# A change to a kernel

A Trainium2 kernel in raw Bass. Each change is traced through the code before it is run; then its result is given, and at the end why.

## The inputs

From the reference program:

~~~python
kernel_name = 'mk_xattn_ffn_d2_seqx_r4_78aa73'
~~~

The reference program's inputs, by name, type and shape:

~~~text
x: float32 [8, 512, 256]
ctx_512: float32 [8, 512, 128]
L0_xattn_Wq: float32 [256, 256]
L0_xattn_bq: float32 [256]
L0_xattn_Wk: float32 [128, 256]
L0_xattn_bk: float32 [256]
L0_xattn_Wv: float32 [128, 256]
L0_xattn_bv: float32 [256]
L0_xattn_Wo: float32 [256, 256]
L0_xattn_bo: float32 [256]
L0_ffn_router_w: float32 [256, 8]
L0_ffn_router_b: float32 [8]
L0_ffn_w1: float32 [8, 256, 1024]
L0_ffn_b1: float32 [8, 1024]
L0_ffn_w2: float32 [8, 1024, 256]
L0_ffn_b2: float32 [8, 256]
L1_xattn_Wq: float32 [256, 256]
L1_xattn_Wkv: float32 [512, 128]
L1_xattn_Wo: float32 [256, 256]
L1_ffn_w_gate: float32 [704, 256]
L1_ffn_w_up: float32 [704, 256]
L1_ffn_w_down: float32 [256, 704]
~~~

## The kernel

This version passes the check below. Parts that the changes do not touch are left out, as marked.

~~~python
from contextlib import ExitStack
import concourse.bass as bass
from concourse import mybir
F32 = mybir.dt.float32
F32R = mybir.dt.float32r
I32 = mybir.dt.int32
U32 = mybir.dt.uint32
ALU = mybir.AluOpType
ACT = mybir.ActivationFunctionType
AX_X = mybir.AxisListType.X
P = 128
B, S, D, C = 8, 512, 256, 128
# ... lines 13 to 27 left out
    def __init__(self, eng, sem, count=0):
        self.eng, self.sem, self.count = eng, sem, count
# ... lines 30 to 33 left out
def reached(eng, sem, value):
    if not isinstance(value, int) or value > 0:
        eng.wait_ge(sem, value)
# ... lines 37 to 40 left out
        def sem(name):
            return ctx.enter_context(nc.semaphore(f"{name}_{tag}"))
# ... lines 43 to 164 left out
def maxima_of(g):
    return [(g, 2 * pl + half, t) for pl in range(HG // 2) for t in range(TB) for half in range(2)]
# ... lines 167 to 189 left out
    def __init__(self, slots, after=None, first=False, last=False):
# ... lines 191 to 208 left out
def plus(before, n, times=1):
    return {k: before[k] + n[k] * times for k in n}
def attention(nc, x_sb, ident, shift, rstd, ctxT, w, tag, background=()):
# ... lines 212 to 215 left out
    with ExitStack() as ctx:
        def sb(name, shape, dt=F32):
            return ctx.enter_context(nc.sbuf_tensor(f"{name}_{tag}", shape, dt))
        def sem(name):
            return ctx.enter_context(nc.semaphore(f"{name}_{tag}"))
# ... lines 221 to 284 left out
        def _(sp):
            def load_context(b):
                sp.dma_start(c_raw[:, :], ctxT[bass.ds(b, 1)].rearrange("a p s -> p (a s)")).then_inc(c_load, 16)
            def spread(b, name):
                parts = (q_hi, q_hi, q_lo) if name == "Q" else (k_hi, k_lo, k_hi)
                for part, src in enumerate(parts):
                    for m in range(KD):
                        dst = rows[name][bass.ds(b, 1), 4 * m:4 * m + 4, :, part * DH:(part + 1) * DH, :]
                        sp.dma_start(dst.rearrange("a q h d s -> (a q h) d s"),
                                     src[:, m, :].bitcast(F32)).then_inc(spread_out[name], 16)
            def stack(b, g):
                for name, dst in (("Q", qs), ("K", ks)):
                    for half in range(2):
                        src = rows[name][bass.ds(b, 1), 2 * g:2 * g + 2, half, :, :]
                        base = HALF_ROWS * half
                        sp.dma_start(dst[base:base + PARTS, 2 * g:2 * g + 2, :].bitcast(F32),
                                     src.rearrange("a q r s -> r (a q) s")).then_inc(stacked[g], 16)
            def max_row(n, g):
                sp.wait_ge(free["dve"], n + 1)
                for half in range(2):
                    row = HALF_ROWS * half + MROW
                    sp.dma_start(qs[row:row + 1, 2 * g:2 * g + 2, :].rearrange("a p (t q) -> a (p t) q", q=P)
                                 .bitcast(F32),
                                 mrow[8 * half:8 * half + 8, :].bitcast(F32)).then_inc(m_landed[g], 16)
# ... lines 309 to 350 left out
        def _(pool):
# ... lines 352 to 365 left out
            def add_output_bias(b):
# ... lines 367 to 369 left out
                xb = x_sb[:, bass.ds(b * TB, TB), :]
# ... lines 371 to 404 left out
        def _(act):
# ... lines 406 to 428 left out
            def normalise(b, t):
                nt = b * TB + t
                nc.scalar.activation(z[:, t, :], x_sb[:, bass.ds(nt, 1), :].rearrange("p a d -> p (a d)"),
                                     ACT.Identity, bias=shift[:, bass.ds(nt, 1)],
                                     scale=rstd[:, bass.ds(nt, 1)]).then_inc(z_ready, 1)
# ... lines 434 to 484 left out
        def _(dve):
# ... lines 486 to 496 left out
            def read(n, name, args, helper, b, groups):
# ... lines 498 to 511 left out
                else:
                    if w.biased:
                        dve.wait_ge(bo_added, b + 1)
                    xt = x_sb[:, bass.ds(b * TB + 2 * args[0], 2), :]
# ... lines 516 to 544 left out
        def _(pe):
# ... lines 546 to 621 left out
            def body(b, tasks, before, first, last):
# ... lines 623 to 636 left out
                for (g, u), slot in tasks.slots:
# ... lines 638 to 645 left out
                    for half in range(2):
                        rows_of = slice(HALF_ROWS * half, HALF_ROWS * half + MROW + 1)
                        done = nc.tensor.matmul(s_bank[u % 2][:, half, :],
# ... lines 649 to 674 left out
I = 704
# ... lines 676 to 711 left out
        def sem(name):
            return ctx.enter_context(nc.semaphore(f"w4_{name}"))
# ... lines 714 to 792 left out
def fp4_network(nc, x_sb, ident, shift, rstd, weights, w_load, out):
    with ExitStack() as ctx:
        def sb(name, shape, dt=F32):
            return ctx.enter_context(nc.sbuf_tensor(f"f4_{name}", shape, dt))
        def sem(name):
            return ctx.enter_context(nc.semaphore(f"f4_{name}"))
# ... lines 799 to 861 left out
        def _(sp):
            with sp.Fori(0, PAIRS) as u:
                sp.wait_ge(x_done, u + 1)
                sp.dma_start(out_t[bass.ds(u * PAIR, PAIR)].rearrange("s p d -> p s d"),
                             x_sb[:, bass.ds(u * PAIR, PAIR), :]).then_inc(stored, 16)
            sp.wait_ge(stored, 16 * PAIRS)
        @block.gpsimd
        def _(pool):
            nc.gpsimd.memset(hq[:, :, I:IK * P], 0.0).then_inc(padded, 1)
            def scale_z(u, r):
                pool.wait_ge(z_rounded, u + 1)
                reached(pool, zT_full, u)
# ... lines 874 to 888 left out
            def scale_h(s):
                def of_tile(u, r):
                    pool.wait_ge(v_ready, u * PAIR + (s + 1))
                    reached(pool, hT_full, u * 2 + (s - 1))
# ... lines 893 to 907 left out
        def _(act):
            def normalise(u, r):
                reached(act, x_steps, u * STEPS)
                for s in range(PAIR):
                    t = u * PAIR + s
                    nc.scalar.activation(z[:, s, :], x_sb[:, bass.ds(t, 1), :].rearrange("p a d -> p (a d)"),
                                         ACT.Identity, bias=shift[:, bass.ds(t, 1)],
                                         scale=rstd[:, bass.ds(t, 1)]).then_inc(z_ready, 1)
            def high_z(u, r):
                act.wait_ge(zT_full, u + 1)
                src = zT_bank[:, 0, :].rearrange("p (k n) -> p k n", k=KD)
                reached(act, zT_lo_ready, u - 1)
                reached(act, first_done, (u - 1) * PAIR)
                nc.scalar.activation(zT_hi[r][:, :, :], src, ACT.Copy).then_inc(zT_read, 1)
                nc.scalar.activation(zT_raw[r][:, :, :], src, ACT.Copy).then_inc(zT_read, 1)
            def silu(s):
                def of_tile(u, r):
                    act.wait_ge(first_done, u * PAIR + (s + 1))
                    reached(act, h_ready, u * PAIR + s)
                    nc.scalar.activation(gated[:, :, :], gate_bank[:, :, 0:HALF], ACT.Silu).then_inc(gated_ready, 1)
                return of_tile
            def high_h(s):
                def of_tile(u, r):
# ... lines 931 to 933 left out
                    reached(act, hT_lo_ready, u * PAIR + (s - 1))
                    reached(act, second_done, u * PAIR + (s - 1))
# ... lines 936 to 940 left out
        def _(dve):
            steps_of = {}
            def x_step(k):
                def of_pair(u, r):
                    if k == 0:
                        dve.wait_ge(z_ready, u * PAIR + PAIR)
                        reached(dve, zq_ready, u)
# ... lines 948 to 952 left out
            def h_step(k):
                def of_pair(u, r):
                    if k == 0:
                        dve.wait_ge(h_ready, u * PAIR + PAIR)
                        reached(dve, hq_ready, (u - 1) * PAIR)
# ... lines 958 to 962 left out
            def product(s):
                def of_tile(u, r):
                    dve.wait_ge(gated_ready, u * PAIR + (s + 1))
                    if s == 0:
                        reached(dve, h_steps, (u - 1) * H_STEPS + FREED)
# ... lines 968 to 970 left out
            def add(u, r):
                dve.wait_ge(second_done, u * PAIR + PAIR)
                xt = x_sb[:, bass.ds(u * PAIR, PAIR), :]
# ... lines 974 to 983 left out
        def _(pe):
# ... lines 985 to 988 left out
            def turn_z(u, r):
                pe.wait_ge(zq_ready, u + 1)
                reached(pe, zT_read, u * 2)
# ... lines 992 to 996 left out
            def first(s):
                def of_tile(u, r):
                    if s == 0:
                        pe.wait_ge(zT_lo_ready, u + 1)
                    reached(pe, h_ready, u * PAIR + s)
# ... lines 1002 to 1010 left out
            def turn_h(s):
                def of_tile(u, r):
                    pe.wait_ge(hq_ready, u * PAIR + (s + 1))
                    reached(pe, hT_read, u * 4 + 2 * s)
# ... lines 1015 to 1019 left out
            def second(s):
                def of_tile(u, r):
                    pe.wait_ge(hT_lo_ready, u * PAIR + (s + 1))
                    if s == 0:
                        reached(pe, x_done, u)
# ... lines 1025 to 1033 left out
E, TOPK, HX = 8, 2, 1024
# ... lines 1035 to 1038 left out
HC = HX // P
HALF_HC = HC // 2
# ... lines 1041 to 1043 left out
def moe_route(nc, x_sb, ident, shift, rstd, route_in, filler_done, z_rows, slot, gates, tile_expert,
              fp4_in, fp4_kept):
    router_w, router_b, before_in, expert_in, tile_in = route_in
    with ExitStack() as ctx:
        def sb(name, shape, dt=F32):
            return ctx.enter_context(nc.sbuf_tensor(f"r_{name}", shape, dt))
        def sem(name):
            return ctx.enter_context(nc.semaphore(f"r_{name}"))
        rw, rb = sb("rw", [P, KD, E]), sb("rb", [P, E])
        before = sb("before", [P, P])
# ... lines 1054 to 1090 left out
        with nc.Block() as block:
# ... lines 1092 to 1154 left out
                                           base[:, :].unsqueeze(1).broadcast_to([P, n, E]), ALU.add))
                chain.then(v.tensor_tensor(place[:, :, :], place[:, :, :],
                                           chosen[:, :, :, :].rearrange("p k t e -> p (k t) e"), ALU.mult))
                chain.then(v.tensor_reduce(slot_f[:, :], place[:, :, :], AX_X, ALU.add))
                v.tensor_copy(slot[:, :], slot_f[:, :])
                chain.then(v.tensor_tensor(past[:, :, :],
                                           tile_id[:, :].unsqueeze(2).broadcast_to([P, SLOT_TILES, E - 1]),
                                           ends[to][:, 0:E - 1].unsqueeze(1).broadcast_to([P, SLOT_TILES, E - 1]),
                                           ALU.is_ge))
                chain.then(v.tensor_reduce(tile_f[:, :], past[:, :, :], AX_X, ALU.add))
                v.tensor_copy(tile_expert[:, :], tile_f[0:1, :])
                dve.wait_ge(gap_exp_ready, 1)
                chain.then(v.tensor_scalar(total_exp[:, :], gap_exp[:, :], 1.0, None, ALU.add))
                chain.then(v.reciprocal(gates[:, 0:NT], total_exp[:, :]))
                v.tensor_tensor(gates[:, NT:2 * NT], gates[:, 0:NT], gap_exp[:, :], ALU.mult)
            @block.scalar
            def _(act):
                for j in range(NT // 2):
                    act.wait_ge(turned, j + 1)
                    reached(act, scored, j - 1)
                    nc.scalar.activation(zT[:, j % 2, :, :, :], zT_bank[j % 2][:, :, :, :],
                                         ACT.Copy).then_inc(zT_ready, 1)
                act.wait_ge(gap_ready, 1)
                nc.scalar.activation(gap_exp[:, :], gap[:, :], ACT.Exp).then_inc(gap_exp_ready, 1)
            @block.tensor
            def _(pe):
                def turn(j):
                    pe.wait_ge(z_ready, 2 * j + 2)
                    reached(pe, zT_ready, j - 1)
                    for t in range(2):
                        for k in range(KD):
                            last = nc.tensor.transpose(zT_bank[j % 2][:, t, k, :], z[:, 2 * j + t, k * P:(k + 1) * P],
                                                       ident)
                    last.then_inc(turned, 1)
                pe.wait_ge(load, 16 * loads)
                turn(0)
                for j in range(NT // 2):
                    if j + 1 < NT // 2:
                        turn(j + 1)
                    pe.wait_ge(zT_ready, j + 1)
                    for t in range(2):
                        for k in range(KD):
                            last = nc.tensor.matmul(logit_bank[:, 2 * j + t, :], zT[:, j % 2, t, k, :], rw[:, k, :],
                                                    start=k == 0, stop=k == KD - 1)
                    last.then_inc(scored, 1)
                pe.wait_ge(ones_ready, 1)
                pe.wait_ge(chosen_ready, 1)
                columns = chosen[:, :, :, :].rearrange("p k t e -> p (k t e)")
                nc.tensor.matmul(rank_bank[:, :, :].rearrange("p c e -> p (c e)"), before[:, :], columns,
                                 start=True, stop=True)
                nc.tensor.matmul(count_bank[:, :, :].rearrange("p c e -> p (c e)"), ones[:, :], columns,
                                 start=True, stop=True).then_inc(ranked, 1)
        def scatter(pool):
            pool.wait_ge(filler_done[0], filler_done[1])
            for c in range(TOPK * NT):
                nc.gpsimd.indirect_dma_start(z_rows, bass.IndirectOffsetOnAxis(ap=slot[:, c:c + 1], axis=0),
                                             z[:, c % NT, :], None).then_inc(scattered, 16)
            pool.wait_ge(scattered, 16 * TOPK * NT)
        fp4_weights(nc, ident, fp4_in, fp4_kept, scatter)
def moe_experts(nc, ident, tile_expert, weights, z_rows, y_rows):
    w1_in, b1_in, w2_in, b2_in = weights
    with ExitStack() as ctx:
        def sb(name, shape, dt=F32):
            return ctx.enter_context(nc.sbuf_tensor(f"e_{name}", shape, dt))
        def sem(name):
            return ctx.enter_context(nc.semaphore(f"e_{name}"))
        def ring(name, shape, dt=F32, n=2):
            return [sb(f"{name}{i}", shape, dt) for i in range(n)]
        w1_raw, w2_raw = ring("w1_raw", [P, KD, HX]), ring("w2_raw", [P, HC, D])
        w1_hi, w1_lo = ring("w1_hi", [P, KD, HX], F32R), ring("w1_lo", [P, KD, HX], F32R)
        w2_hi, w2_lo = ring("w2_hi", [P, HC, D], F32R), ring("w2_lo", [P, HC, D], F32R)
        b1, b2 = ring("b1", [P, HC]), ring("b2", [P, D])
        z = sb("z", [P, ST, D])
        zT_hi, zT_lo = ring("zT_hi", [P, KD, SLOT_TOKENS], F32R), ring("zT_lo", [P, KD, SLOT_TOKENS], F32R)
        h_raw = sb("h_raw", [P, HC, SLOT_TOKENS])
        h_hi, h_lo = sb("h_hi", [P, HC, SLOT_TOKENS], F32R), sb("h_lo", [P, HC, SLOT_TOKENS], F32R)
        y = ring("y", [P, ST, D])
        zT_bank = ctx.enter_context(nc.psum_tensor("e_zT_bank", [P, KD, SLOT_TOKENS], F32))
        h_bank = [ctx.enter_context(nc.psum_tensor(f"e_h_bank{i}", [P, 512], F32)) for i in range(2)]
        y_bank = [[ctx.enter_context(nc.psum_tensor(f"e_y_bank{i}{j}", [P, 512], F32)) for j in range(ST)]
# ... lines 1235 to 1241 stand in the diff
        w2_even, w2_odd = sem("w2_even"), sem("w2_odd")
        z_turned = sem("z_turned")
        z_high, z_split = sem("z_high"), sem("z_split")
        h_full = sem("h_full")
        h_made = sem("h_made")
        h_high, h_split = sem("h_high"), sem("h_split")
        h_used = sem("h_used")
        y_made = sem("y_made")
        y_stored = [sem(f"y_stored{r}") for r in range(2)]
        def h_bank_of(c):
            return h_bank[c % 2][:, 0:SLOT_TOKENS]
        PIECES = 4
        EACH = PIECES // 2
        BEGIN, AHEAD = 3, 2
        K1 = HX // 2
        def pieces(w1, w2, s):
            if s < PIECES:
                return w1[:, s // 2, (s % 2) * K1:(s % 2 + 1) * K1]
            s -= PIECES
            return w2[:, 2 * s:2 * s + 2, :].rearrange("p c d -> p (c d)")
        def over_tiles(eng, body):
            turns = (SLOT_TILES - AHEAD - BEGIN) // 2
            for i in range(BEGIN):
                body(i, i // 2, i % 2, i == 0, False)
            with eng.Fori(0, turns) as j:
                body(j * 2 + BEGIN, j + BEGIN // 2, 1, False, False)
                body(j * 2 + (BEGIN + 1), j + (BEGIN // 2 + 1), 0, False, False)
            for i in range(BEGIN + 2 * turns, SLOT_TILES):
                body(i, i // 2, i % 2, False, i == SLOT_TILES - 1)
        block = ctx.enter_context(nc.Block())
        @block.sync
        def _(sp):
            def expert_of(i):
                return sp.value_load(tile_expert[0:1, bass.ds(i, 1)], min_val=0, max_val=E - 1)
            def load_weights(i, r):
                e = expert_of(i)
                reached(sp, w1_even, (i - 1) * EACH)
                reached(sp, w1_odd, (i - 1) * EACH)
                sp.dma_start(w1_raw[r][:, :, :],
                             w1_in[bass.ds(e, 1)].rearrange("a (k p) n -> p (a k) n", p=P)).then_inc(w1_load[r], 16)
                reached(sp, w2_even, (i - 1) * EACH)
# ... lines 1283 to 1295 stand in the diff
                             .rearrange("(t p) d -> p t d", p=P)).then_inc(z_load, 16)
            def store(i, r):
                sp.wait_ge(y_made, i + 1)
                sp.dma_start(y_rows[bass.ds(i * SLOT_TOKENS, SLOT_TOKENS), :].rearrange("(t p) d -> p t d", p=P),
# ... lines 1300 to 1313 stand in the diff
            load_tokens(1)
            over_tiles(sp, body)
            store(SLOT_TILES - 1, (SLOT_TILES - 1) % 2)
            for r in range(2):
                sp.wait_ge(y_stored[r], 16 * ((SLOT_TILES + 1 - r) // 2))
        @block.gpsimd
        def _(pool):
            def low_odd(i, r, s):
                if s < PIECES:
                    pool.wait_ge(w1_high, i * PIECES + (s + 1))
                    done = w1_odd
                else:
                    if s == PIECES + 1:
                        reached(pool, h_used, (i - 1) * HC)
                    pool.wait_ge(w2_high, i * PIECES + (s - PIECES + 1))
                    done = w2_odd
                nc.gpsimd.tensor_tensor(pieces(w1_lo[r], w2_lo[r], s), pieces(w1_raw[r], w2_raw[r], s),
                                        pieces(w1_hi[r], w2_hi[r], s).bitcast(F32), ALU.subtract).then_inc(done, 1)
            def body(i, half, r, first, last):
                if not last:
                    for s in range(1, 2 * PIECES, 2):
                        low_odd(i + 1, 1 - r, s)
            for s in range(1, 2 * PIECES, 2):
                low_odd(0, 0, s)
            over_tiles(pool, body)
        @block.scalar
        def _(act):
            def high_w(i, half, r, s):
                if s == 0:
                    act.wait_ge(w1_load[r], (half + 1) * 16)
                    reached(act, h_full, (i - 1) * HC)
                elif s == PIECES:
                    act.wait_ge(w2_load[r], (half + 1) * 16)
                    reached(act, h_used, (i - 1) * HC)
                nc.scalar.activation(pieces(w1_hi[r], w2_hi[r], s), pieces(w1_raw[r], w2_raw[r], s),
                                     ACT.Copy).then_inc(w1_high if s < PIECES else w2_high, 1)
            def high_z(i, r):
                act.wait_ge(z_turned, i + 1)
                nc.scalar.activation(zT_hi[r][:, :, :], zT_bank[:, :, :], ACT.Copy).then_inc(z_high, 1)
# ... lines 1353 to 1359 stand in the diff
            def body(i, half, r, first, last):
                for c in range(HC):
                    relu(i, r, c)
                    if not last:
                        if c == 1:
                            high_z(i + 1, 1 - r)
                        high_w(i + 1, half + r, 1 - r, c)
            for s in range(2 * PIECES):
                high_w(0, 0, 0, s)
            high_z(0, 0)
            over_tiles(act, body)
        @block.vector
        def _(dve):
            def low_even(i, r, s):
                if s < PIECES:
                    dve.wait_ge(w1_high, i * PIECES + (s + 1))
                    done = w1_even
                else:
                    if s == PIECES:
                        reached(dve, h_used, (i - 1) * HC)
                    dve.wait_ge(w2_high, i * PIECES + (s - PIECES + 1))
                    done = w2_even
                nc.vector.tensor_tensor(pieces(w1_lo[r], w2_lo[r], s), pieces(w1_raw[r], w2_raw[r], s),
                                        pieces(w1_hi[r], w2_hi[r], s).bitcast(F32), ALU.subtract).then_inc(done, 1)
            def low_z(i, r):
                dve.wait_ge(z_high, i + 1)
                nc.vector.tensor_tensor(zT_lo[r][:, :, :], zT_bank[:, :, :], zT_hi[r][:, :, :].bitcast(F32),
# ... lines 1387 to 1392 stand in the diff
                last.then_inc(y_made, 1)
            def body(i, half, r, first, last):
                for c in range(HC):
                    n = i * HC + c
                    dve.wait_ge(h_made, n + 1)
                    reached(dve, h_used, n - (HC - 1))
                    nc.vector.tensor_copy(h_hi[:, c, :], h_raw[:, c, :]).then_inc(h_high, 1)
                    if not last and c % 2 == 1:
                        low_even(i + 1, 1 - r, c - 1)
                    if not last and c == 2:
                        low_z(i + 1, 1 - r)
                    dve.wait_ge(h_high, n + 1)
                    nc.vector.tensor_tensor(h_lo[:, c, :], h_raw[:, c, :], h_hi[:, c, :].bitcast(F32),
                                            ALU.subtract).then_inc(h_split, 1)
                    if not first and c == LAG:
                        output(i - 1, half - 1 + r, 1 - r)
            for s in range(0, 2 * PIECES, 2):
                low_even(0, 0, s)
            low_z(0, 0)
            over_tiles(dve, body)
            output(SLOT_TILES - 1, (SLOT_TILES - 1) // 2, (SLOT_TILES - 1) % 2)
        @block.tensor
        def _(pe):
            def three(out, hi_w, lo_w, hi_x, lo_x, start, stop):
                nc.tensor.matmul(out, hi_w, hi_x, start=start, stop=False)
                nc.tensor.matmul(out, hi_w, lo_x, start=False, stop=False)
                return nc.tensor.matmul(out, lo_w, hi_x, start=False, stop=stop)
            def turn(i):
                pe.wait_ge(z_load, 16 * (i + 1))
                reached(pe, z_split, i)
                for k in range(KD):
                    for t in range(ST):
                        last = nc.tensor.transpose(zT_bank[:, k, t * P:(t + 1) * P], z[:, t, k * P:(k + 1) * P], ident)
                last.then_inc(z_turned, 1)
            def first_product(i, r, c):
                n = i * HC + c
                if c == 0:
                    pe.wait_ge(w1_even, (i + 1) * EACH)
                    pe.wait_ge(w1_odd, (i + 1) * EACH)
                    pe.wait_ge(z_split, i + 1)
                reached(pe, h_made, n - 1)
                cs = slice(c * P, (c + 1) * P)
                for k in range(KD):
                    last = three(h_bank_of(c), w1_hi[r][:, k, cs], w1_lo[r][:, k, cs], zT_hi[r][:, k, :],
                                 zT_lo[r][:, k, :], k == 0, k == KD - 1)
                last.then_inc(h_full, 1)
            def second_product(i, r, c):
                if c == 0:
                    pe.wait_ge(w2_even, (i + 1) * EACH)
                    pe.wait_ge(w2_odd, (i + 1) * EACH)
                    reached(pe, y_made, i - 1)
                pe.wait_ge(h_split, i * HC + (c + 1))
                for j in range(ST):
                    ts = slice(j * P, (j + 1) * P)
                    last = three(y_bank[r][j][:, 0:D], h_hi[:, c, ts], h_lo[:, c, ts], w2_hi[r][:, c, :],
                                 w2_lo[r][:, c, :], c == 0, c == HC - 1)
                last.then_inc(h_used, 1)
            def body(i, half, r, first, last):
                for c in range(HC):
                    first_product(i, r, c)
                    if not last and c == 0:
                        turn(i + 1)
                    if c >= LAG:
                        second_product(i, r, c - LAG)
                    elif not first:
                        second_product(i - 1, 1 - r, HC - LAG + c)
            turn(0)
            over_tiles(pe, body)
            for c in range(HC - LAG, HC):
                second_product(SLOT_TILES - 1, (SLOT_TILES - 1) % 2, c)
def moe_combine(nc, x_sb, shift, rstd, slot, gates, y_rows, weights):
    RING = 8
    with ExitStack() as ctx:
        got = [ctx.enter_context(nc.sbuf_tensor(f"c_got{i}", [P, D], F32)) for i in range(RING)]
        gathered = [ctx.enter_context(nc.semaphore(f"c_gathered{i}")) for i in range(RING)]
        added = ctx.enter_context(nc.semaphore("c_added"))
        stats = Stats(nc, ctx, "a1", x_sb, shift, rstd)
        weights.stage(ctx)
        order = [k * NT + t for t in range(NT) for k in range(TOPK)]
        with nc.Block() as block:
# ... lines 1473 to 1479 left out
            def _(pool):
                for c, column in enumerate(order):
                    reached(pool, added, c - RING + 1)
                    nc.gpsimd.indirect_dma_start(got[c % RING][:, :], None, y_rows,
                                                 bass.IndirectOffsetOnAxis(ap=slot[:, column:column + 1], axis=0)
                                                 ).then_inc(gathered[c % RING], 16)
            @block.vector
            def _(dve):
                weights.blank(nc.vector)
                weights.split(dve)
                for c, column in enumerate(order):
                    t = c // TOPK
                    dve.wait_ge(gathered[c % RING], 16 * (c // RING + 1))
                    reached(dve, added, c)
# ... lines 1494 to 1500 left out
def cross_attention_blocks(nc, x_in, context_t, wq0, bq0, wk0, bk0, wv0, bv0, wo0, bo0, router_w, router_b,
                           w1, b1, w2, b2, wq1, wk1, wv1, wo1, w_gate, w_up, w_down, identity, before, expert,
# ... lines 1503 to 1506 left out
    with ExitStack() as ctx:
# ... lines 1508 to 1529 left out
        with ExitStack() as layer:
# ... lines 1531 to 1535 left out
            moe_experts(nc, ident, tile_expert, (w1, b1, w2, b2), z_rows, y_rows)
# ... lines 1537 to 1551 left out
def kernel(**inputs):
# ... lines 1553 to 1558 left out
    laid_out = {
# ... lines 1560 to 1566 left out
        "w1": a["L0_ffn_w1"], "b1": a["L0_ffn_b1"].reshape(E, HC, P).transpose(0, 2, 1),
# ... lines 1568 to 1587 left out
~~~

## The check

Each version is built for the chip and then run in the instruction-level simulator with its race detector on. The run must end, and the outputs must be finite and agree with the reference within bounds. A version can fail by a data race, a semaphore race, a deadlock, NaN or inf, wrong values, a read of memory that it has not written, or a refusal by the build. The simulator fills memory that was never written with NaN and refuses most reads of bytes that still belong to an earlier tile.

## Change 1, to the kernel above

~~~diff
--- before.py
+++ after.py
@@ -1235,7 +1235,7 @@
                   for i in range(2)]
         w1_load = [sem(f"w1_load{r}") for r in range(2)]
         w2_load = [sem(f"w2_load{r}") for r in range(2)]
-        b_load = sem("b_load")
+        b1_load, b2_load = sem("b1_load"), sem("b2_load")
         z_load = sem("z_load")
         w1_high, w2_high = sem("w1_high"), sem("w2_high")
         w1_even, w1_odd = sem("w1_even"), sem("w1_odd")
@@ -1283,13 +1283,15 @@
                 reached(sp, w2_odd, (i - 1) * EACH)
                 sp.dma_start(w2_raw[r][:, :, :],
                              w2_in[bass.ds(e, 1)].rearrange("a (c p) d -> p (a c) d", p=P)).then_inc(w2_load[r], 16)
-            def load_biases(i, r):
+            def load_b1(i, r):
                 e = expert_of(i)
-                reached(sp, h_made, (i - 1) * HC + 1)
+                reached(sp, h_made, (i - 1) * HC)
+                sp.dma_start(b1[r][:, :], b1_in[bass.ds(e, 1)].rearrange("a p c -> p (a c)")).then_inc(b1_load, 16)
+            def load_b2(i, r):
+                e = expert_of(i)
                 reached(sp, y_made, i - 1)
-                sp.dma_start(b1[r][:, :], b1_in[bass.ds(e, 1)].rearrange("a p c -> p (a c)")).then_inc(b_load, 16)
                 sp.dma_start(b2[r][:, :], b2_in[bass.ds(e, 1), :].partition_broadcast(P)
-                             .rearrange("p a d -> p (a d)")).then_inc(b_load, 16)
+                             .rearrange("p a d -> p (a d)")).then_inc(b2_load, 16)
             def load_tokens(i):
                 reached(sp, z_turned, i)
                 sp.dma_start(z[:, :, :], z_rows[bass.ds(i * SLOT_TOKENS, SLOT_TOKENS), :]
@@ -1300,14 +1302,17 @@
                              y[r][:, :, :]).then_inc(y_stored[r], 16)
             def body(i, half, r, first, last):
                 ahead = not isinstance(i, int) or i + AHEAD < SLOT_TILES
+                if not last:
+                    load_b1(i + 1, 1 - r)
                 if ahead:
                     load_tokens(i + AHEAD)
                     load_weights(i + AHEAD, r)
                 if not last:
-                    load_biases(i + 1, 1 - r)
+                    load_b2(i + 1, 1 - r)
                 if not first:
                     store(i - 1, 1 - r)
-            load_biases(0, 0)
+            load_b1(0, 0)
+            load_b2(0, 0)
             load_weights(0, 0)
             load_tokens(0)
             load_weights(1, 1)
@@ -1353,7 +1358,7 @@
             def relu(i, r, c):
                 n = i * HC + c
                 if c == 0:
-                    act.wait_ge(b_load, 32 * (i + 1))
+                    act.wait_ge(b1_load, 16 * (i + 1))
                 act.wait_ge(h_full, n + 1)
                 reached(act, h_split, n - (HC - 1))
                 nc.scalar.activation(h_raw[:, c, :], h_bank_of(c), ACT.Relu, bias=b1[r][:, c:c + 1]).then_inc(h_made, 1)
@@ -1387,6 +1392,7 @@
                                         ALU.subtract).then_inc(z_split, 1)
             def output(i, half, r):
                 dve.wait_ge(h_used, (i + 1) * HC)
+                dve.wait_ge(b2_load, 16 * (i + 1))
                 reached(dve, y_stored[r], half * 16)
                 for j in range(ST):
                     last = nc.vector.tensor_tensor(y[r][:, j, :], y_bank[r][j][:, 0:D], b2[r][:, :], ALU.add)
~~~

### Trace

1. The diff, hunk by hunk:
   - Semaphores: `b_load` becomes `b1_load, b2_load`, one more semaphore.
   - `load_biases` splits into `load_b1` (buffers `b1[r]`, waits on `h_made`, raises `b1_load` by 16) and `load_b2` (buffers `b2[r]`, waits on `y_made`, raises `b2_load` by 16). The `h_made` threshold goes from `(i - 1) * HC + 1` to `(i - 1) * HC`.
   - SP `body`: `load_b1(i + 1, 1 - r)` moves to the front, and `load_b2(i + 1, 1 - r)` keeps the old place. The prologue calls both with tile 0.
   - ACT `relu`: the wait becomes `b1_load >= 16 * (i + 1)`.
   - DVE `output`: adds `dve.wait_ge(b2_load, 16 * (i + 1))`.

2. Names and operands. `b_load` had two increments and one wait, and all three are replaced. The DMA patterns are unchanged: `b1[r]` is `[P, HC]` with HC = 1024 / 128 = 8, and `b2[r]` is `[P, D]`. The `e` value is read again in each function from `tile_expert`, which an earlier phase writes. Nothing here is new to the engines.

3. Can `load_b1` overwrite a bias still in use? `b1[r]` has two buffers, so tile i replaces tile i-2. The wait is `h_made >= (i - 1) * 8`, and each `relu` raises `h_made` by one, so tiles 0 to i-2 have made all their reads. Tile 2 waits for 8, which is tile 0's eight reads; tile 5 waits for 32, which is tiles 0 to 3. The buffer contents are protected from an early overwrite.

4. Can `load_b2` overwrite early? Tile i waits for `y_made >= i - 1`. `output` increments once a tile, on the last add, and DVE's adds are issued in order, so tile i-2's reads of `b2[r]` are done. This overwrite is closed too.

5. Does a bias reach its reader? ACT waits for `b1_load >= 16 * (i + 1)` at c == 0, and DVE waits for `b2_load >= 16 * (i + 1)` before the adds. The counts are right if the loads land one after another: 16 for tile 0, 32 for tile 1, 96 for tile 5. The remaining question is whether 16 on `b1_load` can only come from tile 0's load.

6. Run SP from its start. `load_b1(0, 0)` calls `reached(sp, h_made, -8)`, which is skipped, and issues. `load_b2(0, 0)` is skipped past `y_made` at -1. `load_weights(0, 0)` has thresholds of -2 and `load_weights(1, 1)` has 0, all skipped. `load_tokens(0)` has 0, skipped. `load_tokens(1)` waits for `z_turned >= 1`. That needs `turn(0)` on PE, which waits for `z_load >= 16` only. Then `body(0, ...)` runs `load_b1(1, 1)` with `reached(sp, h_made, 0)`, and `reached` does nothing for an int of 0.
   So the second bias load is issued after a wait that concerns tokens only. Nothing between the two requires `b1_load` to have reached 16.

7. What does that do to ACT's `wait_ge(b1_load, 16)` for tile 0? Two DMAs on one semaphore can be in flight. The Trainium skill's page "DMA: Bandwidth & Descriptors" states that completion is not FIFO per issuing engine, that the engines used each post their own +1, and that a HWDGE load on k engines adds 16 - k at once. It describes exactly this case: the later DMA's increments fill the count while the earlier one has not landed. So 16 can be met by a mix of increments from `load_b1(0)` and `load_b1(1)`, and `relu(0, 0, 0)` could then read `b1[0]` before its data is there.

8. Did the old threshold close this? With `(i - 1) * HC + 1`, tile 1's load waited for `h_made >= 1`. That increment comes from `relu(0, 0, 0)`, which itself had waited for `b_load >= 32`. So tile 0's two loads had landed before tile 1's were issued. The new threshold of 0 removes that chain, and it is the one thing that separated the loads.

9. A middle trip, i = 5 in SP's `body`. `load_b1(6)` waits for `h_made >= 40`, tiles 0 to 4 done. The newest load those relus confirm is tile 4's, through `b1_load >= 80`. Tile 5's load was issued in `body(4)` and is confirmed by `relu` of tile 5, which is `h_made` 41. The waits in `body(4)` after it are `z_turned >= 6`, `w1_even`, `w1_odd`, `w2_even`, `w2_odd >= 10` and `y_made >= 4`. None of these comes after a wait for `b1_load >= 96`. The two loads are unordered here too.

10. The same question for `b2_load`. `load_b2(1)` in `body(0)` has `reached(sp, y_made, 0)`, skipped, and `load_b2(0)` is first confirmed by `output(0, ...)`. Before it SP waits in `load_tokens(2)` for `z_turned >= 2` and in `load_weights(2, 0)` for the split counts at 2, none of which needs `b2_load`. In general tile i waits for `y_made >= i - 1`, which confirms tile i-2 and not tile i-1. The two loads are unordered here too.

11. Does the earlier `load_b1` make a cycle? In `body(i)` SP now blocks on all of tile i-1's relus. Those need `w1` of i-1, tokens of i-1 and, interleaved on ACT, tile i's weights and turned tokens, all issued by `body(i - 2)`. DVE's `output(i - 2)` needs `b2` from `body(i - 3)` and the store of tile i-4 from `body(i - 3)`. SP had already issued every one, so no cycle appears.

12. Weighing. Space, shapes, overwrite order and progress hold. Two semaphores each have two loads in flight with no order between them, from the first pair of tiles on every schedule, and ACT and DVE wait on intermediate counts. The early read of `b1[0]` or `b2[0]` follows only if the increments actually mix, so it is the lesser possibility. The forecast is a semaphore race, met first on `b1_load` at tiles 0 and 1.

Verdict before the run: it fails with a semaphore race (chance of passing: 4 in 100).

### Result

The version failed with a semaphore race.

~~~text
SemaphoreRace: Activation (I-5703) waits for semaphore $184 e_b1_load >= 32, which can be met by SP (I-5215) (incremented it to 32) and also by SP (I-5265) (incremented it to 48): on hardware the wait may pass after either.
~~~

## Trying a fix

Step 9 found this fault one trip later: `load_b1(1)` raises `e_b1_load` to 32 and `load_b1(2)` to 48, while `relu` of tile 1 waits for 32. Step 10 asks the same question for `b2_load`. One semaphore per buffer, as `w1_load` has, separates neighbouring loads.

~~~diff
--- before.py
+++ after.py
@@ -1236,5 +1236,6 @@
         w1_load = [sem(f"w1_load{r}") for r in range(2)]
         w2_load = [sem(f"w2_load{r}") for r in range(2)]
-        b1_load, b2_load = sem("b1_load"), sem("b2_load")
+        b1_load = [sem(f"b1_load{r}") for r in range(2)]
+        b2_load = [sem(f"b2_load{r}") for r in range(2)]
         z_load = sem("z_load")
         w1_high, w2_high = sem("w1_high"), sem("w2_high")
@@ -1287,10 +1288,10 @@
                 e = expert_of(i)
                 reached(sp, h_made, (i - 1) * HC)
-                sp.dma_start(b1[r][:, :], b1_in[bass.ds(e, 1)].rearrange("a p c -> p (a c)")).then_inc(b1_load, 16)
+                sp.dma_start(b1[r][:, :], b1_in[bass.ds(e, 1)].rearrange("a p c -> p (a c)")).then_inc(b1_load[r], 16)
             def load_b2(i, r):
                 e = expert_of(i)
                 reached(sp, y_made, i - 1)
                 sp.dma_start(b2[r][:, :], b2_in[bass.ds(e, 1), :].partition_broadcast(P)
-                             .rearrange("p a d -> p (a d)")).then_inc(b2_load, 16)
+                             .rearrange("p a d -> p (a d)")).then_inc(b2_load[r], 16)
             def load_tokens(i):
                 reached(sp, z_turned, i)
@@ -1356,8 +1357,8 @@
                 act.wait_ge(z_turned, i + 1)
                 nc.scalar.activation(zT_hi[r][:, :, :], zT_bank[:, :, :], ACT.Copy).then_inc(z_high, 1)
-            def relu(i, r, c):
+            def relu(i, half, r, c):
                 n = i * HC + c
                 if c == 0:
-                    act.wait_ge(b1_load, 16 * (i + 1))
+                    act.wait_ge(b1_load[r], (half + 1) * 16)
                 act.wait_ge(h_full, n + 1)
                 reached(act, h_split, n - (HC - 1))
@@ -1365,5 +1366,5 @@
             def body(i, half, r, first, last):
                 for c in range(HC):
-                    relu(i, r, c)
+                    relu(i, half, r, c)
                     if not last:
                         if c == 1:
@@ -1393,5 +1394,5 @@
             def output(i, half, r):
                 dve.wait_ge(h_used, (i + 1) * HC)
-                dve.wait_ge(b2_load, 16 * (i + 1))
+                dve.wait_ge(b2_load[r], (half + 1) * 16)
                 reached(dve, y_stored[r], half * 16)
                 for j in range(ST):
~~~

The next increment of `b1_load[r]` follows `h_made >= (i - 1) * HC`, and that of `b2_load[r]` follows `y_made >= i - 1`. Both come after the consumer's wait for tile i-2. Since `half` is i // 2, each tile waits for its own load. The risks are two more semaphores and a hidden second fault. No new wait enters SP, so no cycle is added, and a pass is likely. Chance of passing: 94 in 100.

The patched version passed the check.

The run confirms that a semaphore for each buffer removes the reported race, with no second fault; the patched version was not run on a chip. It did not test the `b2_load` hunks alone. The patch cures the fault and costs two more semaphores. An SP wait on the previous bias load would also do. The try's "one trip later" is false: step 9's pair, loads 5 and 6, lies four trips later.

## Why change 1 failed

The rule comes from the message: a wait must not be met by an increment that it did not count, unless that increment is ordered after the wait or after the increments that the wait counted. `load_b1(2)` follows only tile 0's relus, so it is ordered after neither. In the passing kernel the threshold `(i - 1) * HC + 1` reached tile i-1's first relu, which had itself waited for that tile's bias loads.

A chip could be harmed too (not run): the Trainium skill's DMA page says two DMAs in flight on one semaphore let the later one's increments fill the count, so the relu could read a bias not landed.

The trace in hindsight. The forecast was right. Step 9 decided it: its count shows that the newest bias load is unconfirmed, and the same count with i = 1 gives the message's pair.

Step 12's "met first on `b1_load` at tiles 0 and 1" is false: the message is about tiles 1 and 2. Behind it, step 6's "Nothing between the two requires `b1_load` to have reached 16" is likely false: `z_turned >= 1` needs `z_load >= 16` from a later load on the same 16 engines, whose increments land after those engines' earlier writes by the DMA page. Step 10's tiles 0 and 1 fall likewise, through `z_turned >= 2`. So do step 7's mix of increments from `load_b1(0)` and `load_b1(1)`, step 8's "the one thing that separated the loads" as said of tiles 0 and 1, and step 12's "from the first pair of tiles on every schedule" with its early read of `b1[0]` or `b2[0]`.

A `b2_load` fault was not reported by the run; the patched version has `b2_load[r]`.

To carry over. When a guard before a DMA is loosened, check that the DMA's increment is still ordered after each wait that it could help to meet, or after the increments that such a wait counts. A wait on the previous DMA's count is one way to get that order, not the only one. Protecting the buffer from overwrite is a separate matter; one semaphore per buffer slot restores the order here.
